# WKV stage: one argument step moved between engines and the Vector engine's round split and reordered

A Trainium2 kernel in raw Bass, reviewed for correctness before it was run.

## The reference

~~~python
import numpy as np
import jax
import jax.numpy as jnp
def _softmax(x, axis=-1):
    return jax.nn.softmax(x, axis=axis)
def _gelu(x):
    return jax.nn.gelu(x, approximate=True)
def _silu(x):
    return jax.nn.silu(x)
def _sigmoid(x):
    return jax.nn.sigmoid(x)
def _layernorm(x, axis=-1, eps=1e-05):
    m = jnp.mean(x, axis=axis, keepdims=True)
    v = jnp.var(x, axis=axis, keepdims=True)
    return (x - m) / jnp.sqrt(v + eps)
def _scatter_add(tgt, idx, src, axis=0):
    return tgt.at[idx].add(src)
def _segment_sum(src, seg, n):
    return jax.ops.segment_sum(src, seg, n)
kernel_name = 'mk_early_fusion_d1_tok_img768_r4_f88055'
def setup_inputs(seed: int=0):
    np.random.seed(seed)
    _w = jnp.asarray
    def _rec_inputs():
        import jax
        import jax.numpy as jnp
        _rk = jax.random.key(seed)
        x = -0.000222058 + 0.999998 * jax.random.normal(jax.random.fold_in(_rk, 1), (8, 3, 64, 64), jnp.float32)
        txt = 0.00457738 + 10 * jax.random.normal(jax.random.fold_in(_rk, 2), (8, 512, 192), jnp.float32)
        return (x, txt)
    x, txt = _rec_inputs()
    def _L0_tok_setup():
        import jax, jax.numpy as jnp
        import numpy as np
        B, C, IMG, P = (128, 3, 64, 16)
        HP = IMG // P
        EMBED = 192
        def dct_basis(N, dtype=jnp.float32):
            n = jnp.arange(N, dtype=dtype)
            k = jnp.arange(N, dtype=dtype)[:, None]
            return 2.0 * jnp.cos(jnp.pi * (2.0 * n + 1.0) * k / (2.0 * N))
        key = jax.random.key(seed)
        k1, k2 = jax.random.split(key)
        x = jax.random.normal(k1, (B, C, IMG, IMG), dtype=jnp.float32)
        W = jax.random.normal(k2, (EMBED, C * P * P), dtype=jnp.float32) / np.sqrt(C * P * P)
        return {'x': x, 'W': W}
    _L0_tok_all = _L0_tok_setup()
    _L0_tok_in = {k: v for k, v in _L0_tok_all.items() if k in ('W',)}
    del _L0_tok_all
    def _L0_attn_setup():
        import jax, jax.numpy as jnp
        import numpy as np
        EPS = 1e-05
        B, T, C = (8, 512, 192)
        H = 4 * C
        LAYER_ID, N_LAYER = (4, 12)
        def _ln(x, w, b):
            mu = x.mean(-1, keepdims=True)
            var = ((x - mu) ** 2).mean(-1, keepdims=True)
            return (x - mu) / jnp.sqrt(var + EPS) * w + b
        def _wkv_scan(w, k, v):
            a0 = jnp.zeros(k.shape[1:], k.dtype)
            b0 = jnp.zeros_like(a0)
            m0 = jnp.full_like(a0, -1e+38)
            def step(carry, kv):
                a, b, m = carry
                kt, vt = kv
                mm = jnp.maximum(m + w, kt)
                e1 = jnp.exp(m + w - mm)
                e2 = jnp.exp(kt - mm)
                return ((e1 * a + e2 * vt, e1 * b + e2, mm), (a, b, m))
            _, (A, Bd, M) = jax.lax.scan(step, (a0, b0, m0), (k, v))
            return (A, Bd, M)
        def bi_wkv(w, u, k, v):
            kt = jnp.swapaxes(k, 0, 1)
            vt = jnp.swapaxes(v, 0, 1)
            af, bf, mf = _wkv_scan(w, kt, vt)
            ab, bb, mb = _wkv_scan(w, kt[::-1], vt[::-1])
            ab, bb, mb = (ab[::-1], bb[::-1], mb[::-1])
            kk = kt + u
            M = jnp.maximum(jnp.maximum(mf, mb), kk)
            ef = jnp.exp(mf - M)
            eb = jnp.exp(mb - M)
            ec = jnp.exp(kk - M)
            y = (ef * af + eb * ab + ec * vt) / (ef * bf + eb * bb + ec)
            return jnp.swapaxes(y, 0, 1)
        key = jax.random.key(seed)
        ks = jax.random.split(key, 9)
        x = jax.random.normal(ks[0], (B, T, C), jnp.float32)
        r01 = LAYER_ID / (N_LAYER - 1)
        h = np.arange(C, dtype=np.float64)
        decay = (-5.0 + 8.0 * (h / (C - 1)) ** (0.7 + 1.3 * r01)).astype(np.float32)
        zigzag = ((np.arange(C) + 1) % 3 - 1).astype(np.float32) * 0.5
        first = (np.float32(np.log(0.3)) + zigzag).astype(np.float32)
        s = 0.02
        return {'x': x, 'ln1_w': jnp.ones((C,), jnp.float32), 'ln1_b': jnp.zeros((C,), jnp.float32), 'ln2_w': jnp.ones((C,), jnp.float32), 'ln2_b': jnp.zeros((C,), jnp.float32), 'decay': jnp.asarray(decay), 'first': jnp.asarray(first), 'Wk_a': s * jax.random.normal(ks[1], (C, C), jnp.float32), 'Wv_a': s * jax.random.normal(ks[2], (C, C), jnp.float32), 'Wr_a': s * jax.random.normal(ks[3], (C, C), jnp.float32), 'Wo_a': s * jax.random.normal(ks[4], (C, C), jnp.float32), 'Wk_f': s * jax.random.normal(ks[5], (H, C), jnp.float32), 'Wv_f': s * jax.random.normal(ks[6], (C, H), jnp.float32), 'Wr_f': s * jax.random.normal(ks[7], (C, C), jnp.float32)}
    _L0_attn_all = _L0_attn_setup()
    _L0_attn_in = {k: v for k, v in _L0_attn_all.items() if k in ('ln1_w', 'ln1_b', 'ln2_w', 'ln2_b', 'decay', 'first', 'Wk_a', 'Wv_a', 'Wr_a', 'Wo_a', 'Wk_f', 'Wv_f', 'Wr_f')}
    del _L0_attn_all
    def _L0_ffn_setup():
        import jax, jax.numpy as jnp
        import numpy as np
        QN, QP = (-8, 7)
        def round_pass(x):
            return x + jax.lax.stop_gradient(jnp.round(x) - x)
        def _quant_act(x, alpha_a):
            a = alpha_a.mean()
            return round_pass(jnp.clip(x / a, QN, QP))
        def _quant_w(w, alpha_w):
            return round_pass(jnp.clip(w / alpha_w[:, None], QN, QP))
        key = jax.random.key(seed)
        ks = jax.random.split(key, 9)
        B, S, D, H = (16, 256, 192, 768)
        def unif(k, shape):
            return jax.random.uniform(k, shape, jnp.float32, 0.02, 0.1)
        return {'x0': jax.random.normal(ks[0], (B, S, D), jnp.float32), 'w1': jax.random.normal(ks[1], (H, D), jnp.float32) * 0.02, 'b1': jax.random.normal(ks[2], (H,), jnp.float32) * 0.02, 'alpha_w1': unif(ks[3], (H,)), 'alpha_a1': unif(ks[4], (D,)), 'w2': jax.random.normal(ks[5], (D, H), jnp.float32) * 0.02, 'b2': jax.random.normal(ks[6], (D,), jnp.float32) * 0.02, 'alpha_w2': unif(ks[7], (D,)), 'alpha_a2': unif(ks[8], (H,))}
    _L0_ffn_all = _L0_ffn_setup()
    _L0_ffn_in = {k: v for k, v in _L0_ffn_all.items() if k in ('w1', 'b1', 'alpha_w1', 'alpha_a1', 'w2', 'b2', 'alpha_w2', 'alpha_a2')}
    del _L0_ffn_all
    return {'x': x, 'txt': txt, 'L0_tok_W': _L0_tok_in['W'], 'L0_attn_ln1_w': _L0_attn_in['ln1_w'], 'L0_attn_ln1_b': _L0_attn_in['ln1_b'], 'L0_attn_ln2_w': _L0_attn_in['ln2_w'], 'L0_attn_ln2_b': _L0_attn_in['ln2_b'], 'L0_attn_decay': _L0_attn_in['decay'], 'L0_attn_first': _L0_attn_in['first'], 'L0_attn_Wk_a': _L0_attn_in['Wk_a'], 'L0_attn_Wv_a': _L0_attn_in['Wv_a'], 'L0_attn_Wr_a': _L0_attn_in['Wr_a'], 'L0_attn_Wo_a': _L0_attn_in['Wo_a'], 'L0_attn_Wk_f': _L0_attn_in['Wk_f'], 'L0_attn_Wv_f': _L0_attn_in['Wv_f'], 'L0_attn_Wr_f': _L0_attn_in['Wr_f'], 'L0_ffn_w1': _L0_ffn_in['w1'], 'L0_ffn_b1': _L0_ffn_in['b1'], 'L0_ffn_alpha_w1': _L0_ffn_in['alpha_w1'], 'L0_ffn_alpha_a1': _L0_ffn_in['alpha_a1'], 'L0_ffn_w2': _L0_ffn_in['w2'], 'L0_ffn_b2': _L0_ffn_in['b2'], 'L0_ffn_alpha_w2': _L0_ffn_in['alpha_w2'], 'L0_ffn_alpha_a2': _L0_ffn_in['alpha_a2']}
def reference(x, txt, L0_tok_W, L0_attn_ln1_w, L0_attn_ln1_b, L0_attn_ln2_w, L0_attn_ln2_b, L0_attn_decay, L0_attn_first, L0_attn_Wk_a, L0_attn_Wv_a, L0_attn_Wr_a, L0_attn_Wo_a, L0_attn_Wk_f, L0_attn_Wv_f, L0_attn_Wr_f, L0_ffn_w1, L0_ffn_b1, L0_ffn_alpha_w1, L0_ffn_alpha_a1, L0_ffn_w2, L0_ffn_b2, L0_ffn_alpha_w2, L0_ffn_alpha_a2):
    import jax
    import jax.numpy as jnp
    def _L0_tok_ref(x, W):
        import jax, jax.numpy as jnp
        import numpy as np
        B, C, IMG, P = (128, 3, 64, 16)
        HP = IMG // P
        EMBED = 192
        def dct_basis(N, dtype=jnp.float32):
            n = jnp.arange(N, dtype=dtype)
            k = jnp.arange(N, dtype=dtype)[:, None]
            return 2.0 * jnp.cos(jnp.pi * (2.0 * n + 1.0) * k / (2.0 * N))
        b = x.shape[0]
        xp = x.reshape(b, C, HP, P, HP, P).transpose(0, 2, 4, 1, 3, 5)
        D = dct_basis(P, xp.dtype)
        y = jnp.einsum('bhwcnm,kn,lm->bhwckl', xp, D, D)
        y = y.reshape(b, HP, HP, C * P * P)
        y = jnp.einsum('bhwf,ef->bhwe', y, W)
        return y.reshape(b, HP * HP, EMBED)
    def _L0_attn_ref(x, ln1_w, ln1_b, ln2_w, ln2_b, decay, first, Wk_a, Wv_a, Wr_a, Wo_a, Wk_f, Wv_f, Wr_f):
        import jax, jax.numpy as jnp
        import numpy as np
        EPS = 1e-05
        B, T, C = (8, 512, 192)
        H = 4 * C
        LAYER_ID, N_LAYER = (4, 12)
        def _ln(x, w, b):
            mu = x.mean(-1, keepdims=True)
            var = ((x - mu) ** 2).mean(-1, keepdims=True)
            return (x - mu) / jnp.sqrt(var + EPS) * w + b
        def _wkv_scan(w, k, v):
            a0 = jnp.zeros(k.shape[1:], k.dtype)
            b0 = jnp.zeros_like(a0)
            m0 = jnp.full_like(a0, -1e+38)
            def step(carry, kv):
                a, b, m = carry
                kt, vt = kv
                mm = jnp.maximum(m + w, kt)
                e1 = jnp.exp(m + w - mm)
                e2 = jnp.exp(kt - mm)
                return ((e1 * a + e2 * vt, e1 * b + e2, mm), (a, b, m))
            _, (A, Bd, M) = jax.lax.scan(step, (a0, b0, m0), (k, v))
            return (A, Bd, M)
        def bi_wkv(w, u, k, v):
            kt = jnp.swapaxes(k, 0, 1)
            vt = jnp.swapaxes(v, 0, 1)
            af, bf, mf = _wkv_scan(w, kt, vt)
            ab, bb, mb = _wkv_scan(w, kt[::-1], vt[::-1])
            ab, bb, mb = (ab[::-1], bb[::-1], mb[::-1])
            kk = kt + u
            M = jnp.maximum(jnp.maximum(mf, mb), kk)
            ef = jnp.exp(mf - M)
            eb = jnp.exp(mb - M)
            ec = jnp.exp(kk - M)
            y = (ef * af + eb * ab + ec * vt) / (ef * bf + eb * bb + ec)
            return jnp.swapaxes(y, 0, 1)
        Bn, Tn, Cn = x.shape
        h = _ln(x, ln1_w, ln1_b)
        k = h @ Wk_a.T
        v = h @ Wv_a.T
        sr = jax.nn.sigmoid(h @ Wr_a.T)
        y = bi_wkv(decay / Tn, first / Tn, k, v)
        x = x + sr * y @ Wo_a.T
        h = _ln(x, ln2_w, ln2_b)
        kf = jnp.square(jax.nn.relu(h @ Wk_f.T))
        x = x + jax.nn.sigmoid(h @ Wr_f.T) * (kf @ Wv_f.T)
        return x
    def _L0_ffn_ref(x0, w1, b1, alpha_w1, alpha_a1, w2, b2, alpha_w2, alpha_a2):
        import jax, jax.numpy as jnp
        import numpy as np
        QN, QP = (-8, 7)
        def round_pass(x):
            return x + jax.lax.stop_gradient(jnp.round(x) - x)
        def _quant_act(x, alpha_a):
            a = alpha_a.mean()
            return round_pass(jnp.clip(x / a, QN, QP))
        def _quant_w(w, alpha_w):
            return round_pass(jnp.clip(w / alpha_w[:, None], QN, QP))
        xq = _quant_act(x0, alpha_a1)
        wq1 = _quant_w(w1, alpha_w1)
        x1 = jnp.einsum('bsd,hd->bsh', xq, wq1)
        x1 = x1 * alpha_w1 * alpha_a1.mean() + b1
        x1 = jax.nn.gelu(x1, approximate=False)
        x1 = jnp.clip(x1, -10.0, 10.0)
        hq = _quant_act(x1, alpha_a2)
        wq2 = _quant_w(w2, alpha_w2)
        x2 = jnp.einsum('bsh,dh->bsd', hq, wq2)
        x2 = x2 * alpha_w2 * alpha_a2.mean() + b2
        return x2
    h = _L0_tok_ref(x, L0_tok_W)
    h = jnp.concatenate([h, txt], axis=1)
    h = h + _L0_attn_ref(_layernorm(h, axis=-1), L0_attn_ln1_w, L0_attn_ln1_b, L0_attn_ln2_w, L0_attn_ln2_b, L0_attn_decay, L0_attn_first, L0_attn_Wk_a, L0_attn_Wv_a, L0_attn_Wr_a, L0_attn_Wo_a, L0_attn_Wk_f, L0_attn_Wv_f, L0_attn_Wr_f)
    h = h + _L0_ffn_ref(_layernorm(h, axis=-1), L0_ffn_w1, L0_ffn_b1, L0_ffn_alpha_w1, L0_ffn_alpha_a1, L0_ffn_w2, L0_ffn_b2, L0_ffn_alpha_w2, L0_ffn_alpha_a2)
    return h
_drawn_inputs = setup_inputs
def setup_inputs(seed=0):
    import zlib
    import numpy as np
    out = dict(_drawn_inputs(seed))
    spreads = {'L0_attn_ln1_w': (1.0, 0.6),
     'L0_attn_ln1_b': (0.0, 0.8),
     'L0_attn_ln2_w': (1.0, 0.6),
     'L0_attn_ln2_b': (0.0, 0.8)}
    factors = {'L0_attn_decay': 8.0,
     'L0_attn_first': 200.0,
     'L0_attn_Wk_a': 8.0,
     'L0_attn_Wv_a': 8.0,
     'L0_attn_Wr_a': 8.0,
     'L0_attn_Wo_a': 8.0,
     'L0_attn_Wk_f': 8.0,
     'L0_attn_Wv_f': 8.0,
     'L0_attn_Wr_f': 8.0,
     'L0_ffn_w1': 8.0,
     'L0_ffn_b1': 37.981,
     'L0_ffn_alpha_w1': 8.0,
     'L0_ffn_w2': 8.0,
     'L0_ffn_b2': 64.0,
     'L0_ffn_alpha_w2': 8.0,
     'L0_ffn_alpha_a2': 200.0}
    for name, (base, spread) in spreads.items():
        noise = np.random.default_rng([zlib.crc32(name.encode()), seed]).standard_normal(out[name].shape)
        drawn = base * np.exp(spread * noise) if base else spread * noise
        out[name] = jnp.asarray(drawn.astype(out[name].dtype))
    for name, factor in factors.items():
        out[name] = (out[name] * factor).astype(out[name].dtype)
    return out
~~~

## The kernel before

This version passed the check below.

Parts that the change does not touch are left out, as marked.

~~~python
from contextlib import ExitStack
import concourse.bass as bass
from concourse import mybir
F32 = mybir.dt.float32
F16 = mybir.dt.float16
BF16 = mybir.dt.bfloat16
ALU = mybir.AluOpType
ACT = mybir.ActivationFunctionType
AX_X = mybir.AxisListType.X
P = 128
B, TXT, C, HID = 8, 512, 192, 768
IMG = 16
T = IMG + TXT
CA, CB = 128, C - 128
PAIRS = B // 2
SLOTS = B + PAIRS
QT = TXT // P
TILES = 1 + B * QT
G = HID // P
EPS = 1e-5
WSCALE = 256.0
MAGIC = 1.5 * 2.0 ** 23
QN, QP = -8.0, 7.0
POOL_SQUARES = (2, 5)
UP_BANK = (2, 3, 4, 5, 0, 1)
CLIP = 10.0
NEG = -1e38
KVR = 3 * C
GB = 3 * CA
PATCHES = P
COLS = {name: i for i, name in enumerate(
    ["ln1_w", "ln1_wb", "ln1_b", "ln1_bb", "ln2_w", "ln2_wb", "ln2_b", "ln2_bb", "decay", "decay_b", "first", "first_b",
     "alpha_w2", "alpha_w2b"])}
NCOL = len(COLS) + 2 * G
ROWS = {"alpha_a2": (0, HID), "alpha_a1": (HID, C), "alpha_w2": (HID + C, C), "b2": (HID + 2 * C, C)}
NROW = HID + 3 * C
def fusion_kernel(nc, txt, xt, kron, tok_w, ident, cols, rows, attn_w, kf_src, rf_src, wo_src, vf_src, w1, w2, out):
    with ExitStack() as ctx:
        def sb(name, shape, dt=F32):
            return ctx.enter_context(nc.sbuf_tensor(name, shape, dt))
        def sem(name):
            return ctx.enter_context(nc.semaphore(name))
        hid = sb("hid", [P, TILES, C])
        x1 = sb("x1", [P, TILES, C])
        k_all = sb("k_all", [P, SLOTS, T])
        v_all = sb("v_all", [P, SLOTS, T])
        r_all = sb("r_all", [P, SLOTS, T])
        id32 = sb("id32", [P, P])
        id16 = sb("id16", [P, P], F16)
# ... lines 50 to 60 left out
        lnw = sb("lnw", [P, 4])
        rate = sb("rate", [P, 2, SLOTS])
        bias = sb("bias", [P, 16])
        aw1c = col[:, len(COLS):len(COLS) + G]
# ... lines 65 to 76 left out
        HI, LO_B, LO_A, SPLIT = 0, C, C + CB, 2 * C
        ARENA = 12688
# ... lines 79 to 100 left out
        W2 = 2 * (T + 1)
        env = [carve(W2) for _ in range(2)]
        sa = carve(W2)
        sbk = carve(W2)
        decay = [carve(2 * T) for _ in range(2)]
        gain = [carve(2 * T) for _ in range(2)]
        peak = [carve(T) for _ in range(2)]
        mix = [carve(3 * T) for _ in range(2)]
        inverse, minus_id = (z[:].rearrange("p q n -> p (q n)")[:, a:a + n] for a, n in ((0, T), (T, P)))
        own_part = z16[:].rearrange("p a n -> p (a n)").bitcast(F32)[:, 0:T]
# ... lines 111 to 131 left out
        psum = ctx.enter_context(nc.psum_tensor("psum", [P, 8, 512], F32))
        bank = [psum[:, i] for i in range(8)]
        TH = T // 2
# ... lines 135 to 148 left out
        k_stored, v_stored, r_stored = sem("k_stored"), sem("v_stored"), sem("r_stored")
        k_copied, env_ready, peak_step, peak_ready, own_arg = (sem(n) for n in ("k_copied", "env_ready", "peak_step", "peak_ready", "own_arg"))
        decay_arg, gain_arg, mix_arg = sem("decay_arg"), sem("gain_arg"), sem("mix_arg")
        decay_exp, gain_exp, mix_exp = sem("decay_exp"), sem("gain_exp"), sem("mix_exp")
        gain_v_ready, sums_b_ready, sums_a_ready = sem("gain_v_ready"), sem("sums_b_ready"), sem("sums_a_ready")
        edges_ready, den_parts, num_parts, own_num = (sem(n) for n in ("edges_ready", "den_parts", "num_parts", "own_num"))
        den_summed, num_summed, den_log, inverse_ready, y_scaled, y_ready = (
            sem(n) for n in ("den_summed", "num_summed", "den_log", "inverse_ready", "y_scaled", "y_ready"))
        ry_ready, attn_done, x2_ready, hx_ready = (sem(n) for n in ("ry_ready", "attn_done", "x2_ready", "hx_ready"))
        z2_ready, z2_turned, hi2_ready, lo2_ready, z16b_ready = (
# ... lines 159 to 178 left out
        def mlp(b, pair=None, odd=0):
            s = Step(b, pair, odd)
            if s.image:
                s.n, s.before, s.par = 1, QT, 1
            elif not (isinstance(b, int) and b == 0):
                s.n, s.before, s.par = b + 1, b * QT + 1, 1 - odd
            s.before_two = QT if isinstance(s.n, int) and s.n == 3 else s.before - 2 * QT
            return s
        def tile(a, t):
            return a[:, bass.ds(t, 1), :].rearrange("p a c -> p (a c)")
        def slot(a, j):
            return a[:, bass.ds(j, 1), :].rearrange("p a t -> p (a t)")
        def excl(buf):
# ... lines 192 to 198 left out
        def at_least(eng, semaphore, value):
            if not isinstance(value, int) or value > 0:
                eng.wait_ge(semaphore, value)
        def twice(ap):
            return bass.AP(ap.tensor, ap.offset, [list(ap.ap[0]), [0, 2], list(ap.ap[1])])
        def halves(ap, n=T):
            return ap.rearrange("p (a n) -> p a n", n=n)
        def img_slots(a):
# ... lines 207 to 209 left out
        def img_b(a):
            return a[:, B:SLOTS, 0:IMG]
        def hold(eng, semaphore, value):
            eng.wait_ge(semaphore, value)
            if not isinstance(value, int):
                eng.sem_inc(held, 1)
        def projection_schedule(eng, round_of):
# ... lines 217 to 226 left out
        def done_pair(now):
            if not now or now.par or (isinstance(now.n, int) and now.n == 0):
                return None
            return PAIRS - 1 if now.image else now.pair - 1
# ... lines 231 to 247 left out
        def wkv_schedule(eng, round_of, before_last=None):
            round_of(0, 0, 2)
            with eng.Fori(0, (SLOTS - 4) // 2) as i:
                round_of(i * 2 + 1, 1, 2)
                round_of(i * 2 + 2, 0, 2)
            for j in range(SLOTS - 3, SLOTS):
                if j == SLOTS - 1 and before_last:
                    before_last()
                round_of(j, j % 2, min(2, SLOTS - 1 - j))
        block = ctx.enter_context(nc.Block())
        @block.sync
        def _(sp):
# ... lines 260 to 273 left out
            sp.wait_ge(text_odd_loaded, PAIRS * 16)
            sp.wait_ge(y_ready, SLOTS)
            for dst, src in ((row, rows.to_broadcast([P, NROW])), (w1_raw, w1), (w2_raw, w2)):
                sp.dma_start(dst, src).then_inc(ffn_loaded, 16)
# ... lines 278 to 288 left out
                store_text(b, b * QT + QT + 1)
            sp.wait_ge(stored, 16 * (B + B))
        @block.gpsimd
        def _(pool):
            nc.gpsimd.memset(minus_half[:], -0.5).then_inc(setup_pool, 1)
            pool.wait_ge(setup_pool, 1)
            def powers(s):
                n = s.n
                var, rs = mv2[:, s.par, 0:s.nt, 1], rs2[:, s.par]
                hold(pool, stats_ready, n + 1)
                nc.gpsimd.tensor_scalar(rs[:, 0, 0:s.nt], var, EPS, None, ALU.add).then_inc(power_step, 1)
                nc.gpsimd.tensor_scalar(rs[:, 1, 0:s.nt], var, 1.0 + EPS, EPS * EPS, ALU.mult, ALU.add).then_inc(power_step, 1)
                pool.wait_ge(power_step, 2 * n + 2)
                nc.gpsimd.tensor_tensor(rs[:, :, 0:s.nt], rs[:, :, 0:s.nt],
                                        minus_half[:].rearrange("p (a n) -> p a n", a=2)[:, :, 0:s.nt], ALU.pow).then_inc(powers_ready, 1)
            powers(Step(0, 0, 0))
            def projection_round(now, then, after):
                if after:
                    powers(after)
                if isinstance(now and now.n, int) and now.n == 1:
                    for i, (scaled, w) in enumerate(((kf_scaled, kf_w), (rf_scaled, rf_w))):
                        pool.wait_ge(mlp_hi_ready, i + 1)
                        for h in range(2):
                            nc.gpsimd.tensor_tensor(w[:, 2 * h + 1], scaled[:, h], w[:, 2 * h], ALU.subtract).then_inc(mlp_split, 1)
            projection_schedule(pool, projection_round)
            def own(j, par):
                if not (isinstance(j, int) and j == 0):
                    hold(pool, num_summed, j)
                nc.gpsimd.tensor_tensor(own_part, halves(mix[par])[:, 2], slot(v_all, j), ALU.mult).then_inc(own_num, 1)
            def arguments(j, par):
                pool.wait_ge(env_ready, j + 1)
                nc.gpsimd.tensor_tensor(halves(decay[par]), excl(env[par]), incl(env[par]), ALU.subtract).then_inc(decay_arg, 1)
                if not (isinstance(j, int) and j < 2):
                    hold(pool, den_parts, j - 1)
                pool.wait_ge(peak_ready, j + 1)
                nc.gpsimd.tensor_tensor(halves(mix[par])[:, 0:2], excl(env[par]), twice(peak[par]), ALU.subtract).then_inc(mix_arg, 1)
            def own_argument(j, par):
                if not (isinstance(j, int) and j < 2):
                    hold(pool, den_summed, j - 1)
                hold(pool, peak_ready, j + 1)
                nc.gpsimd.tensor_tensor(halves(mix[par])[:, 2], slot(k_all, j), peak[par], ALU.subtract).then_inc(own_arg, 1)
            def weighted(j, par):
                pool.wait_ge(mix_exp, j + 1)
                pool.wait_ge(sums_b_ready, j + 1)
                nc.gpsimd.tensor_tensor(excl(sbk), halves(mix[par])[:, 0:2], excl(sbk), ALU.mult).then_inc(den_parts, 1)
            def wkv_round(j, par, ahead):
                weighted(j, par)
                own(j, par)
                if ahead:
                    own_argument(j + 1, 1 - par)
                if ahead == 2:
                    arguments(j + 2, par)
            pool.wait_ge(k_stored, 2 + B + PAIRS)
            pool.wait_ge(v_stored, 2 + B + PAIRS)
            arguments(0, 0)
            own_argument(0, 0)
            arguments(1, 1)
            wkv_schedule(pool, wkv_round)
            def powers2(s):
                hold(pool, stats2_ready, s.n + 1)
                rs = rs2[:, 0, 0, 0:s.nt]
                nc.gpsimd.tensor_scalar(rs, mv2[:, 0, 0:s.nt, 1], EPS, None, ALU.add).then_inc(power2_step, 1)
                pool.wait_ge(power2_step, s.n + 1)
                nc.gpsimd.tensor_tensor(rs, rs, minus_half[:, 0:s.nt], ALU.pow).then_inc(powers2_ready, 1)
            def add_x2(s):
                for q in range(s.nt):
                    nc.gpsimd.tensor_tensor(tile(hid, s.tile + q), tile(hid, s.tile + q), tile(x1, s.tile + q), ALU.add).then_inc(hx_ready, 1)
            def powers3(s, end):
                rs = rs2[:, 1, 0, 0:s.nt]
                hold(pool, stats3_ready, s.n + 1)
                nc.gpsimd.tensor_scalar(rs, mv2[:, 1, 0:s.nt, 1], EPS, None, ALU.add).then_inc(power3_step, 1)
                pool.wait_ge(power3_step, s.n * 2 + 1)
                nc.gpsimd.tensor_tensor(rs, rs, minus_half[:, 0:s.nt], ALU.pow).then_inc(power3_step, 1)
                hold(pool, power3_step, s.n * 2 + 2)
                nc.gpsimd.tensor_scalar(rs, rs, aq[:, 1:2], None, ALU.mult).then_inc(powers3_ready, 1)
                if end:
                    finish(mlp(B - 2, PAIRS - 1, 0))
                hold(pool, xs_ready, s.before + s.nt)
                for q in range(s.nt):
                    nc.gpsimd.tensor_tensor(tile(hid, s.tile + q), tile(hid, s.tile + q), b2s[:], ALU.add).then_inc(h3b_ready, 1)
            def finish(s):
                for q in range(s.nt):
                    pool.wait_ge(y2_ready, s.before + min(s.nt, q // 2 * 2 + 2))
                    hold(pool, h3b_ready, s.before + q + 1)
                    nc.gpsimd.tensor_tensor(tile(hid, s.tile + q), tile(hid, s.tile + q), y2[:, q], ALU.add).then_inc(out_ready, 1)
            def square(s, g):
                pool.wait_ge(kf_relu, s.n * G + g + 1)
                nc.gpsimd.tensor_tensor(kf[:, g, 0:s.nw], kf[:, g, 0:s.nw], kf[:, g, 0:s.nw], ALU.mult).then_inc(kf_ready, 1)
            def round_of(now, last, then):
                end = not (now or then)
                if last:
                    powers3(last, end)
# ... lines 381 to 386 left out
                if last and (then or end):
                    finish(last)
            pool.wait_ge(constants_ready, 1)
            mlp_schedule(pool, round_of)
        @block.vector
        def _(dve):
# ... lines 393 to 398 left out
            V = nc.vector
# ... lines 400 to 419 left out
            for h in range(2):
# ... lines 421 to 423 left out
                settled()
                did(V.tensor_tensor(kvr_w[:, 2 * h + 1], wtmp, kvr_w[:, 2 * h], ALU.subtract))
                settled()
            dve.wait_ge(ident_loaded, 16)
# ... lines 428 to 445 left out
            def image_tokens():
# ... lines 447 to 456 left out
                settled()
                V.tensor_tensor(rf_bias[CB:P], wtmp[CB:P, 0:C], rf_bias[CB:P], ALU.subtract).then_inc(bias_copied, 1)
                dve.wait_ge(bias_copied, 2)
            def write_z(src, s, par, which):
                for q in range(s.nt):
                    ins = V.tensor_scalar(z[:, q], tile(src, s.tile + q), mv2[:, par, q, 0:1], rs2[:, par, which, q:q + 1],
                                          ALU.subtract, ALU.mult)
                return ins
            def low_half(s, halves_, hi, lo):
                dve.wait_ge(hi, s.n + 1)
                h = halves_[:, 0:s.nt]
                V.tensor_tensor(h[:, :, LO_A:SPLIT], z[:, 0:s.nt, 0:CA], h[:, :, 0:CA], ALU.subtract)
                V.tensor_tensor(h[:, :, LO_B:LO_A], z[:, 0:s.nt, CA:C], h[:, :, CA:C], ALU.subtract).then_inc(lo, 1)
            def projection_round(now, then, after):
                if then:
# ... lines 472 to 478 left out
                    dve.wait_ge(vb_done, pair + 1)
                    V.tensor_scalar(v_all[:, bass.ds(pair + B, 1), IMG:T].rearrange("p a t -> p (a t)"), bank[6][:],
                                    1 / WSCALE, bias[:, 4:5], ALU.mult, ALU.add).then_inc(v_stored, 1)
                if then:
                    low_half(then, halves1, hi_ready, lo_ready)
                    for q in range(then.nt):
                        V.tensor_scalar(tile(x1, then.tile + q), tile(hid, then.tile + q), mv2[:, then.par, q, 0:1],
                                        rs2[:, then.par, 0, q:q + 1], ALU.subtract, ALU.mult)
                if now and isinstance(now.n, int) and now.n == 0:
                    image_tokens()
                if now:
                    dve.wait_ge(va_done, now.n + 1)
                    if now.image:
                        V.tensor_scalar(img_slots(v_all), img_cols(bank[3][:, 0:P]), 1 / WSCALE, bias[:, 1:2], ALU.mult, ALU.add).then_inc(v_stored, 1)
                        dve.wait_ge(vb_done, PAIRS + 1)
                        V.tensor_scalar(img_b(v_all), bank[6][:, 0:64].rearrange("p (g t) -> p g t", g=PAIRS),
                                        1 / WSCALE, bias[:, 4:5], ALU.mult, ALU.add).then_inc(v_stored, 1)
                    else:
                        V.tensor_scalar(slot(v_all, now.b)[:, IMG:T], bank[3][:],
                                        1 / WSCALE, bias[:, 1:2], ALU.mult, ALU.add).then_inc(v_stored, 1)
            projection_schedule(dve, projection_round)
            F0, B0 = 1, T + 1
            dve.wait_ge(projected, 1 + B)
            dve.wait_ge(mlp_split, 4)
            for buf, val in ((env[0], NEG), (env[1], NEG), (sa, 0.0), (sbk, 0.0)):
                V.memset(buf[:, 0:1], val).then_inc(edges_ready, 1)
                V.memset(buf[:, 2 * T + 1:2 * T + 2], val).then_inc(edges_ready, 1)
            V.tensor_scalar(minus_id, id32[:], -1.0, None, ALU.mult).then_inc(edges_ready, 1)
            dve.wait_ge(edges_ready, 9)
            dve.wait_ge(k_stored, 2 + B + PAIRS)
            def maxima(j, par):
                wb = rate[:, 0, bass.ds(j, 1)].to_broadcast([P, T])
                V.tensor_tensor_scan(env[par][:, F0:F0 + T], wb, slot(k_all, j), NEG, ALU.add, ALU.max)
                dve.wait_ge(k_copied, j + 1)
                V.tensor_tensor_scan(env[par][:, B0:B0 + T][:, ::-1], wb, gain[par][:, T:2 * T][:, ::-1], NEG, ALU.add, ALU.max).then_inc(env_ready, 1)
            def peaks(j, par):
                u = rate[:, 1, bass.ds(j, 1)]
                k_t = slot(k_all, j)
                dve.wait_ge(env_ready, j + 1)
                V.tensor_tensor(peak[par], env[par][:, 0:T], env[par][:, T + 2:2 * T + 2], ALU.max).then_inc(peak_step, 1)
                dve.wait_ge(peak_step, j + 1)
                V.scalar_tensor_tensor(peak[par], k_t, u, peak[par], ALU.add, ALU.max).then_inc(peak_ready, 1)
            def gain_values(j, par):
                dve.wait_ge(gain_exp, j + 1)
                V.tensor_tensor(halves(gain_v), halves(gain[par]), twice(slot(v_all, j)), ALU.mult).then_inc(gain_v_ready, 1)
            def sums_b(j, par):
                dve.wait_ge(decay_exp, j + 1)
                if not (isinstance(j, int) and j == 0):
                    dve.wait_ge(den_summed, j)
                d, g = halves(decay[par]), halves(gain[par])
                V.tensor_tensor_scan(sbk[:, F0:F0 + T], d[:, 0], g[:, 0], 0.0, ALU.mult, ALU.add)
                V.tensor_tensor_scan(sbk[:, B0:B0 + T][:, ::-1], d[:, 1][:, ::-1], g[:, 1][:, ::-1], 0.0, ALU.mult, ALU.add).then_inc(sums_b_ready, 1)
            def sums_a(j, par):
                d, gv2 = halves(decay[par]), halves(gain_v)
                dve.wait_ge(gain_v_ready, j + 1)
                if not (isinstance(j, int) and j == 0):
                    dve.wait_ge(num_summed, j)
                V.tensor_tensor_scan(sa[:, F0:F0 + T], d[:, 0], gv2[:, 0], 0.0, ALU.mult, ALU.add)
                V.tensor_tensor_scan(sa[:, B0:B0 + T][:, ::-1], d[:, 1][:, ::-1], gv2[:, 1][:, ::-1], 0.0, ALU.mult, ALU.add).then_inc(sums_a_ready, 1)
                dve.wait_ge(sums_a_ready, j + 1)
                dve.wait_ge(mix_exp, j + 1)
                V.tensor_tensor(excl(sa), halves(mix[par])[:, 0:2], excl(sa), ALU.mult).then_inc(num_parts, 1)
            def finish(j):
                dve.wait_ge(inverse_ready, j + 1)
                V.tensor_tensor(den_sum, den_sum, halves(inverse, TH), ALU.mult)
                dve.wait_ge(num_summed, j + 1)
                V.tensor_tensor(halves(inverse, TH), num_sum, halves(inverse, TH), ALU.mult).then_inc(y_scaled, 1)
                dve.wait_ge(y_scaled, j + 1)
                V.scalar_tensor_tensor(halves(slot(k_all, j), TH), den_sum, 2.0, halves(inverse, TH), ALU.subtract, ALU.mult).then_inc(y_ready, 1)
            def wkv_round(j, par, ahead):
                if ahead:
                    peaks(j + 1, 1 - par)
                gain_values(j, par)
                sums_b(j, par)
                if not (isinstance(j, int) and j == 0):
                    finish(j - 1)
                sums_a(j, par)
                if ahead == 2:
                    maxima(j + 2, par)
            def gate_y(s):
                at_least(dve, attn_done, s.n)
                if s.image:
                    for a in range(2):
                        V.scalar_tensor_tensor(img_cols(rya[:, 0:P])[:, a], img_slots(r_all)[:, a], 1.0, img_slots(k_all)[:, a], ALU.add, ALU.mult)
                    V.scalar_tensor_tensor(ryb[:, 0:64].rearrange("p (g t) -> p g t", g=PAIRS), img_b(r_all), 1.0, img_b(k_all), ALU.add, ALU.mult).then_inc(ry_ready, 1)
                else:
                    rows, at = slice(s.half, s.half + CB), s.pair + B
                    V.scalar_tensor_tensor(rya, slot(r_all, s.b)[:, IMG:T], 1.0, slot(k_all, s.b)[:, IMG:T], ALU.add, ALU.mult)
                    V.scalar_tensor_tensor(ryb[rows], slot(r_all, at)[rows, IMG:T], 1.0, slot(k_all, at)[rows, IMG:T],
                                           ALU.add, ALU.mult).then_inc(ry_ready, 1)
            def residual2(s):
                dve.wait_ge(attn_done, s.n + 1)
                for q in range(s.nt):
                    V.scalar_tensor_tensor(tile(x1, s.tile + q), tile_pair(q // 2)[:, q % 2], -0.5,
                                           tile(x1, s.tile + q), ALU.mult, ALU.add).then_inc(x2_ready, 1)
                hold(dve, x2_ready, s.before + s.nt)
                statistics(s, 0, stat2_step, stats2_ready, x1)
            maxima(0, 0)
            peaks(0, 0)
            maxima(1, 1)
            def start_mlps():
                dve.wait_ge(y_ready, B + 1)
                gate_y(mlp(0, 0, 0))
            wkv_schedule(dve, wkv_round, start_mlps)
            residual2(mlp(0, 0, 0))
            finish(SLOTS - 1)
            def normalize2(s):
                at_least(dve, lo2_ready, s.n)
                dve.wait_ge(powers2_ready, s.n + 1)
                write_z(x1, s, 0, 0).then_inc(z2_ready, 1)
            def squares(s, groups):
                for g in groups:
                    dve.wait_ge(kf_relu, s.n * G + g + 1)
                    V.tensor_tensor(kf[:, g, 0:s.nw], kf[:, g, 0:s.nw], kf[:, g, 0:s.nw], ALU.mult).then_inc(kf_ready, 1)
            def gate(s, q):
                dve.wait_ge(gate_tanh, s.before + q + 1)
                V.scalar_tensor_tensor(gv[:, q % 2], th[:, q % 2], 1.0, bank[2 + q % 2][:, 0:C], ALU.add, ALU.mult).then_inc(gated, 1)
            def residual3(s, q):
                dve.wait_ge(gated, s.before + q + 1)
                dve.wait_ge(hx_ready, s.before + q + 1)
                V.scalar_tensor_tensor(tile(hid, s.tile + q), gv[:, q % 2], 0.5, tile(hid, s.tile + q), ALU.mult, ALU.add).then_inc(h3_ready, 1)
            def statistics3(s, q):
                hold(dve, h3_ready, s.before + q + 1)
                V.bn_stats(st[:, 1, q], tile(hid, s.tile + q)).then_inc(stat3_step, 1)
                if q == s.nt - 1:
                    hold(dve, stat3_step, s.before + s.nt)
                    for t in range(s.nt):
                        ins = V.bn_aggr(mv2[:, 1, t], st[:, 1, t])
                    ins.then_inc(stats3_ready, 1)
            def quantize_x(s):
                dve.wait_ge(powers3_ready, s.n + 1)
                for q in range(s.nt):
                    V.tensor_scalar(xs[:, q], tile(hid, s.tile + q), mv2[:, 1, q, 0:1], rs2[:, 1, 0, q:q + 1],
                                    ALU.subtract, ALU.mult).then_inc(xs_ready, 1)
                dve.wait_ge(xs_ready, s.before + s.nt)
                V.tensor_scalar(xs[:, 0:s.nt], xs[:, 0:s.nt], QP, QN, ALU.min, ALU.max).then_inc(xs_clipped, 1)
                dve.wait_ge(xs_clipped, s.n + 1)
                at_least(dve, xq_turned, s.n)
                V.tensor_scalar(xq[:, 0:s.nt], xs[:, 0:s.nt], MAGIC, MAGIC, ALU.add, ALU.subtract).then_inc(xq_ready, 1)
            def turned(s):
                dve.wait_ge(xq_turned, s.n + 1)
                at_least(dve, up_done, s.n * G)
                ps = bank[1][:].bitcast(BF16).rearrange("p (a n) -> p a n", a=2)
                V.tensor_copy(xqt[:, 0, 0:s.nw], ps[:, 0, 0:s.nw])
                V.tensor_copy(xqt[0:CB, 1, 0:s.nw], ps[0:CB, 1, 0:s.nw]).then_inc(xqt_ready, 1)
            def quantize(dst, raw, inv):
                did(V.tensor_tensor(raw, raw, inv, ALU.mult))
                settled()
                did(V.tensor_scalar(raw, raw, QP, QN, ALU.min, ALU.max))
                settled()
                did(V.tensor_scalar(dst, raw, MAGIC, MAGIC, ALU.add, ALU.subtract))
            def prepare_ffn_1():
                dve.wait_ge(ffn_loaded, 16 * 3)
# ... lines 632 to 635 left out
            def prepare_scales():
# ... lines 637 to 649 left out
                settled()
                did(V.scalar_tensor_tensor(aq[:, 6:7], aq[:, 3:4], -CLIP, aq[:, 7:8], ALU.mult, ALU.max))
                settled()
                did(V.tensor_scalar(aq[:, 4:5], aq[:, 6:7], QP, None, ALU.min))
                did(V.tensor_scalar(aq[:, 5:6], aq[:, 6:7], -1.0, QN, ALU.mult, ALU.max))
                settled()
            def scale_hidden(s, pair):
# ... lines 657 to 659 left out
            def round_hidden(s, pair):
                g = 2 * pair
                dve.wait_ge(ge_scaled, s.n * (G // 2) + pair + 1)
                V.tensor_scalar(ge[:, g:g + 2, 0:s.nw], ge[:, g:g + 2, 0:s.nw], aq[:, 5:6], MAGIC, ALU.max, ALU.add).then_inc(ge_rounded, 1)
            def scaled_out(s):
                at_least(dve, out_ready, s.before)
# ... lines 666 to 669 left out
            def round_of(now, last, then):
# ... lines 671 to 715 left out
                if last:
                    scaled_out(last)
            dve.wait_ge(y_ready, SLOTS)
            mlp_schedule(dve, round_of)
        @block.scalar
        def _(act):
            A = nc.scalar
# ... lines 723 to 745 left out
            def projection_round(now, then, after):
# ... lines 747 to 749 left out
                if pair is not None:
                    hold(act, kb_done, pair + 1)
                    store(slot(k_all, pair + B)[:, IMG:T], bank[5][:], ACT.Identity, 3, k_stored)
                    hold(act, projected, pair * 2 + 2)
                    store(slot(r_all, pair + B)[:, IMG:T], bank[7][:], ACT.Tanh, 13, r_stored)
                if now:
                    hold(act, ka_done, now.n + 1)
                    if now.image:
                        store(img_slots(k_all), img_cols(bank[2][:, 0:P]), ACT.Identity, 0, k_stored)
                    else:
                        store(slot(k_all, now.b)[:, IMG:T], bank[2][:], ACT.Identity, 0, k_stored)
                if then:
                    if not now:
                        act.wait_ge(constants_ready, 1)
                    take_turned(then, z16s[then.par], z_turned, z16_ready)
                if now:
# ... lines 766 to 768 left out
                    else:
                        store(slot(r_all, now.b)[:, IMG:T], bank[4][:], ACT.Tanh, 12, r_stored)
                if now and isinstance(now.n, int) and now.n == 0:
                    split_mlp_weights()
                if now and now.image:
                    act.wait_ge(kb_done, PAIRS + 1)
                    store(img_b(k_all), bank[5][:, 0:64].rearrange("p (g t) -> p g t", g=PAIRS), ACT.Identity, 3, k_stored)
                    act.wait_ge(projected, B + 1)
                    store(img_b(r_all), bank[7][:, 0:64].rearrange("p (g t) -> p g t", g=PAIRS), ACT.Tanh, 13, r_stored)
# ... lines 778 to 782 left out
            def mixes(j, par):
                act.wait_ge(mix_arg, j + 1)
                A.activation(mix[par][:, 0:2 * T], mix[par][:, 0:2 * T], ACT.Exp)
                act.wait_ge(own_arg, j + 1)
                A.activation(mix[par][:, 2 * T:3 * T], mix[par][:, 2 * T:3 * T], ACT.Exp, bias=rate[:, 1, bass.ds(j, 1)]).then_inc(mix_exp, 1)
            def gains(j, par):
                act.wait_ge(gain_arg, j + 1)
                A.activation(halves(gain[par], TH), gain_args, ACT.Exp).then_inc(gain_exp, 1)
            def invert(j):
                act.wait_ge(den_summed, j + 1)
                if not (isinstance(j, int) and j == 0):
                    act.wait_ge(y_ready, j)
                A.activation(halves(inverse, TH), den_sum, ACT.Ln).then_inc(den_log, 1)
                act.wait_ge(den_log, j + 1)
                A.activation(inverse, inverse, ACT.Exp, scale=-1.0).then_inc(inverse_ready, 1)
            def copy_k(j, par):
                if not (isinstance(j, int) and j < 2):
                    hold(act, gain_v_ready, j - 1)
                    hold(act, sums_b_ready, j - 1)
                A.activation(gain[par][:, T:2 * T], slot(k_all, j), ACT.Copy).then_inc(k_copied, 1)
            def wkv_round(j, par, ahead):
                if not (isinstance(j, int) and j == 0):
                    invert(j - 1)
                if ahead:
                    decays(j + 1, 1 - par)
                if ahead == 2:
                    copy_k(j + 2, par)
                if ahead:
                    gains(j + 1, 1 - par)
                    mixes(j + 1, 1 - par)
# ... lines 813 to 821 left out
            wkv_schedule(act, wkv_round)
            invert(SLOTS - 1)
            def relus(s):
                at_least(act, gate_done, s.before)
# ... lines 826 to 828 left out
            def gate(s, q):
                act.wait_ge(gate_done, s.before + q + 1)
                at_least(act, gated, s.before + max(q - 1, 0))
                A.activation(th[:, q % 2], bank[2 + q % 2][:, 256:256 + C], ACT.Tanh, scale=0.5 / WSCALE).then_inc(gate_tanh, 1)
            def gelus(s):
# ... lines 834 to 857 left out
            act.preload_act_table_set("gelu_and_others")
            act.wait_ge(y_ready, SLOTS)
            z16s = (z16, z16_odd2)
            act.wait_ge(inv_spread, 1)
# ... lines 862 to 865 left out
        def _(pe):
# ... lines 867 to 904 left out
            def project_a(s, j, stored, done):
                if s.image:
                    pe.wait_ge(stored, 3 * PAIRS - 1)
                elif s.par:
                    pe.wait_ge(stored, s.pair * 3 + 1)
                elif not (isinstance(s.pair, int) and s.pair == 0):
                    pe.wait_ge(stored, s.pair * 3 - 1)
                group(bank[2 + j][:, 0:s.nw], kvr_w, slice(j * CA, (j + 1) * CA), z16s[s.par], slice(0, s.nw)).then_inc(done, 1)
            def projection_round(now, then, after):
# ... lines 914 to 922 left out
                if now:
                    project_a(now, 2, r_stored, ra_done)
                if now and isinstance(now.n, int) and now.n == 0:
                    image_tokens()
                if now:
# ... lines 928 to 942 left out
            def gain_arguments(j, par):
                hold(pe, env_ready, j + 1)
                if not (isinstance(j, int) and j == 0):
                    hold(pe, gain_exp, j)
                for i in range(4):
                    at = i % 2 * TH
                    pe.matmul(gain_args[:, i], id32[:], gain[par][:, T + at:T + at + TH], start=True, stop=False)
                    mm = pe.matmul(gain_args[:, i], minus_id[:], incl(env[par])[:, i // 2, at:at + TH], start=False, stop=True)
                mm.then_inc(gain_arg, 1)
            def summed(dst, states, own, done):
# ... lines 953 to 957 left out
            def sums(j, par):
                hold(pe, den_parts, j + 1)
                if not (isinstance(j, int) and j == 0):
                    hold(pe, y_ready, j)
                summed(den_sum, sbk, mix[par][:, 2 * T:3 * T], den_summed)
                hold(pe, own_num, j + 1)
                hold(pe, num_parts, j + 1)
                summed(num_sum, sa, own_part, num_summed)
            def wkv_round(j, par, ahead):
                sums(j, par)
                if ahead == 2:
                    gain_arguments(j + 2, par)
            def attention_out(s):
                pe.wait_ge(ry_ready, s.n + 1)
                if not (isinstance(s.n, int) and s.n < 3):
                    pe.wait_ge(y2_ready, s.before_two)
                if s.image:
# ... lines 975 to 989 left out
            def start_mlps():
                pe.wait_ge(gain_exp, SLOTS)
                attention_out(mlp(0, 0, 0))
            wkv_schedule(pe, wkv_round, start_mlps)
# ... lines 994 to 998 left out
            def squared_in(s):
                pe.wait_ge(z16b_ready, s.n + 1)
                for g in range(G):
                    if g < 2:
                        if isinstance(s.n, int) and s.n < 2:
                            pe.wait_ge(inv_copied, 2)
                        else:
# ... lines 1006 to 1009 left out
            def gated_out(s, last):
# ... lines 1011 to 1013 left out
                for q in range(s.nt):
                    cols = slice(q * P, (q + 1) * P)
                    at_least(pe, gated, s.before + max(q - 1, 0))
                    ps = bank[2 + q % 2]
                    for g in range(G):
# ... lines 1019 to 1054 left out
            def round_of(now, last, then):
# ... lines 1056 to 1070 left out
                if last:
                    down(last, then)
            pe.wait_ge(y_ready, SLOTS)
            for g in range(G):
                pe.matmul(inv_psum[:, g * P:(g + 1) * P], inverses[:, g:g + 1].to_broadcast([P, P]), id32[:], start=True, stop=True)
# ... lines 1076 to 1080 left out
def kernel(**inputs):
# ... lines 1082 to 1108 left out
    args = {n: nc.dram_tensor(n, x.shape, mybir.dt.from_np(x.dtype), kind="ExternalInput").ap() for n, x in arrays.items()}
    out = nc.dram_tensor("out", (B, T, C), F32, kind="ExternalOutput").ap()
# ... lines 1111 to 1113 left out
~~~

## The change

The change takes the subtraction `k - peak` for the token's own term off the Pool engine and gives it to the Vector engine, so that Pool's round holds only the weighted sums, the own product and the wide argument subtractions. On the Vector engine, `peaks`, `finish` and the tail of `sums_a` are each split in two. Independent work is placed between each producer and its dependent second half, so that the waits on `peak_step`, `y_scaled`, `sums_a_ready` and `mix_exp` cost less. The arithmetic and the semaphore counts stay as they were.

~~~diff
--- before.py
+++ after.py
@@ -321,28 +321,20 @@
                 if not (isinstance(j, int) and j < 2):
                     hold(pool, den_parts, j - 1)
                 pool.wait_ge(peak_ready, j + 1)
                 nc.gpsimd.tensor_tensor(halves(mix[par])[:, 0:2], excl(env[par]), twice(peak[par]), ALU.subtract).then_inc(mix_arg, 1)
-            def own_argument(j, par):
-                if not (isinstance(j, int) and j < 2):
-                    hold(pool, den_summed, j - 1)
-                hold(pool, peak_ready, j + 1)
-                nc.gpsimd.tensor_tensor(halves(mix[par])[:, 2], slot(k_all, j), peak[par], ALU.subtract).then_inc(own_arg, 1)
             def weighted(j, par):
                 pool.wait_ge(mix_exp, j + 1)
                 pool.wait_ge(sums_b_ready, j + 1)
                 nc.gpsimd.tensor_tensor(excl(sbk), halves(mix[par])[:, 0:2], excl(sbk), ALU.mult).then_inc(den_parts, 1)
             def wkv_round(j, par, ahead):
                 weighted(j, par)
                 own(j, par)
-                if ahead:
-                    own_argument(j + 1, 1 - par)
                 if ahead == 2:
                     arguments(j + 2, par)
             pool.wait_ge(k_stored, 2 + B + PAIRS)
             pool.wait_ge(v_stored, 2 + B + PAIRS)
             arguments(0, 0)
-            own_argument(0, 0)
             arguments(1, 1)
             wkv_schedule(pool, wkv_round)
             def powers2(s):
                 hold(pool, stats2_ready, s.n + 1)
@@ -511,14 +503,20 @@
                 V.tensor_tensor_scan(env[par][:, F0:F0 + T], wb, slot(k_all, j), NEG, ALU.add, ALU.max)
                 dve.wait_ge(k_copied, j + 1)
                 V.tensor_tensor_scan(env[par][:, B0:B0 + T][:, ::-1], wb, gain[par][:, T:2 * T][:, ::-1], NEG, ALU.add, ALU.max).then_inc(env_ready, 1)
             def peaks(j, par):
+                dve.wait_ge(env_ready, j + 1)
+                V.tensor_tensor(peak[par], env[par][:, 0:T], env[par][:, T + 2:2 * T + 2], ALU.max).then_inc(peak_step, 1)
+            def peaks_2(j, par):
                 u = rate[:, 1, bass.ds(j, 1)]
                 k_t = slot(k_all, j)
-                dve.wait_ge(env_ready, j + 1)
-                V.tensor_tensor(peak[par], env[par][:, 0:T], env[par][:, T + 2:2 * T + 2], ALU.max).then_inc(peak_step, 1)
                 dve.wait_ge(peak_step, j + 1)
                 V.scalar_tensor_tensor(peak[par], k_t, u, peak[par], ALU.add, ALU.max).then_inc(peak_ready, 1)
+            def own_argument(j, par):
+                if not (isinstance(j, int) and j < 2):
+                    dve.wait_ge(den_summed, j - 1)
+                dve.wait_ge(peak_ready, j + 1)
+                V.tensor_tensor(halves(mix[par])[:, 2], slot(k_all, j), peak[par], ALU.subtract).then_inc(own_arg, 1)
             def gain_values(j, par):
                 dve.wait_ge(gain_exp, j + 1)
                 V.tensor_tensor(halves(gain_v), halves(gain[par]), twice(slot(v_all, j)), ALU.mult).then_inc(gain_v_ready, 1)
             def sums_b(j, par):
@@ -534,28 +532,37 @@
                 if not (isinstance(j, int) and j == 0):
                     dve.wait_ge(num_summed, j)
                 V.tensor_tensor_scan(sa[:, F0:F0 + T], d[:, 0], gv2[:, 0], 0.0, ALU.mult, ALU.add)
                 V.tensor_tensor_scan(sa[:, B0:B0 + T][:, ::-1], d[:, 1][:, ::-1], gv2[:, 1][:, ::-1], 0.0, ALU.mult, ALU.add).then_inc(sums_a_ready, 1)
+            def weighted(j, par):
                 dve.wait_ge(sums_a_ready, j + 1)
                 dve.wait_ge(mix_exp, j + 1)
                 V.tensor_tensor(excl(sa), halves(mix[par])[:, 0:2], excl(sa), ALU.mult).then_inc(num_parts, 1)
             def finish(j):
                 dve.wait_ge(inverse_ready, j + 1)
                 V.tensor_tensor(den_sum, den_sum, halves(inverse, TH), ALU.mult)
                 dve.wait_ge(num_summed, j + 1)
                 V.tensor_tensor(halves(inverse, TH), num_sum, halves(inverse, TH), ALU.mult).then_inc(y_scaled, 1)
+            def finish_2(j):
                 dve.wait_ge(y_scaled, j + 1)
                 V.scalar_tensor_tensor(halves(slot(k_all, j), TH), den_sum, 2.0, halves(inverse, TH), ALU.subtract, ALU.mult).then_inc(y_ready, 1)
             def wkv_round(j, par, ahead):
                 if ahead:
                     peaks(j + 1, 1 - par)
                 gain_values(j, par)
+                if ahead:
+                    peaks_2(j + 1, 1 - par)
                 sums_b(j, par)
                 if not (isinstance(j, int) and j == 0):
                     finish(j - 1)
+                if ahead:
+                    own_argument(j + 1, 1 - par)
+                if not (isinstance(j, int) and j == 0):
+                    finish_2(j - 1)
                 sums_a(j, par)
                 if ahead == 2:
                     maxima(j + 2, par)
+                weighted(j, par)
             def gate_y(s):
                 at_least(dve, attn_done, s.n)
                 if s.image:
                     for a in range(2):
@@ -574,15 +581,18 @@
                 hold(dve, x2_ready, s.before + s.nt)
                 statistics(s, 0, stat2_step, stats2_ready, x1)
             maxima(0, 0)
             peaks(0, 0)
+            peaks_2(0, 0)
+            own_argument(0, 0)
             maxima(1, 1)
             def start_mlps():
                 dve.wait_ge(y_ready, B + 1)
                 gate_y(mlp(0, 0, 0))
             wkv_schedule(dve, wkv_round, start_mlps)
             residual2(mlp(0, 0, 0))
             finish(SLOTS - 1)
+            finish_2(SLOTS - 1)
             def normalize2(s):
                 at_least(dve, lo2_ready, s.n)
                 dve.wait_ge(powers2_ready, s.n + 1)
                 write_z(x1, s, 0, 0).then_inc(z2_ready, 1)
~~~

## The check

The check is the build for the chip, then a run in the instruction-level simulator with its race detector on. The run must end, and the outputs must be finite and agree with the reference within bounds. The ways it can end:

A. it passes
B. a data race: two accesses to the same memory (SBUF, PSUM or DRAM) that nothing orders, a PSUM bank conflict among them
C. a semaphore race: a wait that different increments can meet, or an increment or clear that is not ordered with a wait and can change what the wait sees
D. deadlock or hang: instructions wait on each other for ever, whether the build finds the cycle, the simulator stops, or the run times out
E. NaN or inf turns up in an output or on the way
F. wrong values: finite, but they differ from the reference by more than the check allows
G. a read of memory that was never written or still holds another tile's data, or an access out of bounds
H. the build refuses the kernel: no space, an operand or instruction that the hardware rules do not allow, or a check of the builder such as low-precision accumulation
I. the chip stops the program with an error

## The review, before the run

**Own part of `mix` (new writer: DVE).** `own_argument(j+1, 1-par)` overwrites `mix[1-par][2T:3T]`, which slot j-1 used.
- PE's denominator read is covered by `dve.wait_ge(den_summed, j - 1)` with its argument shifted by one.
- Pool's `own(j-1)` read used to be ordered by Pool's own wait, `hold(pool, num_summed, j)` in `own(j)`. It is now covered by `dve.wait_ge(num_summed, j + 1)` in `finish(j-1)`, because PE holds `own_num` before it sums the numerator.
- In trip 0 `mix[1]` is fresh. Safe.

**First two thirds of `mix`.** DVE's `weighted(j)` now follows `maxima(j+2)`, so `env_ready` no longer tells Pool that this read is over. Pool's write in `arguments(j+2)` also waits `peak_ready >= j+3`. That increment comes from `peaks_2(j+2)` in DVE round j+1, after `weighted(j)`. Safe.

**`decay`, `sa`, `sbk`.** `sums_a(j)` still precedes `maxima(j+2)`, so `env_ready` protects `decay[par]`. `sa` waits `num_summed`, and `sbk` waits `den_summed`. Safe.

**`peak`.** `peaks(j+1)` overwrites slot j-1's peak. Pool's read of that peak is finished because `weighted(j-1)` waited `mix_exp >= j` at the end of the previous round. Safe.

**`den_sum`, `num_sum`, `inverse`.** `finish_2` still waits `y_scaled`. PE does not overwrite the sums before `y_ready`. `own_argument` in between touches none of them. Safe.

**Counts.** `own_arg` rises once in the prologue and once in each of the 11 rounds with `ahead`, which makes 12 = SLOTS. `peak_step`, `peak_ready`, `y_scaled`, `y_ready` and `num_parts` also total 12.

**Deadlock.** `peaks_2(j+1)` now sits behind `gain_exp >= j+1`. That comes from ACT's previous round and PE's round j-2, and neither needs `peak_ready` of j+1. `maxima(j+2)` needs `copy_k(j+2)`, which needs `gain_v_ready` and `sums_b_ready` of round j, both issued earlier on DVE. No cycle.

**`env` (least trusted).** `maxima(j+2, par)` overwrites `env[par]`, which slot j's readers used. On other engines those readers are PE's `gain_arguments(j)` and two Pool subtractions in `arguments(j)`. The second of these, which raises `mix_arg`, reads `excl(env[par])`.

Before the change, `dve.wait_ge(mix_exp, j + 1)` stood ahead of `maxima`, and `mix_exp` follows `mix_arg`. That wait now lives in `weighted`, after `maxima`.

For j >= 1 another path remains. `sums_a(j)` waits `num_summed >= j`, hence `own_num >= j`, hence Pool's `own(j-1)`, which follows `arguments(j)` in Pool's program.

For j = 0 every such wait is skipped by `if not (isinstance(j, int) and j == 0)` or `j < 2`. From `maxima(0, 0)` on, and apart from `k_copied` up to 2, DVE's waits before `maxima(2, 0)` are:
- `env_ready`, `peak_step`, `peak_ready` and `gain_v_ready`, which are its own;
- `gain_exp >= 1`, which covers PE's read;
- `decay_exp >= 1`, which covers only Pool's first subtraction.

The first scan then writes `env[0][:, 1:T+1]`. Pool's `mix_arg` subtraction of slot 0 reads columns 0..T-1 of that buffer. `dve.wait_ge(k_copied, j + 1)` would help through ACT order, but it stands after this first scan and protects only the backward scan.

An order could still come from ACT's prologue, which is not shown. It would exist if `mixes(0)` preceded `gains(0)` or `copy_k(1)` there. The round's own order is decays, copy_k, gains, mixes, so `mixes` most likely comes last and gives no order. In time Pool probably finishes early, so the values would be right, but a detector that follows ordering would report the pair.

**Shapes and numerics.** The moved operands are [128, T] fp32 in SBUF starting at partition 0, and the formulas are unchanged. DVE's setup waits (`projected`, `mlp_split`, `k_stored`) are at least as strong as Pool's were for this arena region.

Chances: A 0.27, B 0.63, C 0.02, D 0.03, E 0.005, F 0.02, G 0.01, H 0.01, I 0.005.

Forecast: B

## The result

The version failed with a data race.

~~~text
RaceCondition: Single-core race (core 0)
WRITE(arena) without proper synchronization with prior op READ(arena) which is Pool instruction #39, but this WRITE is only synchronized with Pool instructions through #38.
Prior Instruction I-220 :  PL TensorTensor wait:S[peak_ready]>=1 out=[dt.float32@arena_set+9512:[[12688, 128], [1, 1056]]] in=[dt.float32@arena_set:[[12688, 128], [530, 2], [1, 528]], dt.float32@arena_set+8456:[[12688, 128], [0, 2], [1, 528]]] op=AluOpType.subtract  update:S[mix_arg]++1
Current Instruction I-1181 : DVE TensorScalarPtr out=[dt.float32@arena_set+1:[[12688, 128], [1, 528]]] in=[dt.float32@rate_set+2:[[24, 128], [0, 528]], -100000000000000000000000000000000000000, dt.float32@k_all_set+1056:[[6336, 128], [1, 528]]] op0=AluOpType.add reverse0=False op1=AluOpType.max reverse1=False apply_transpose=False is_tensor_scalar_addr=False is_scalar_tensor_tensor=True is_tensor_tensor_scan=True negate_second_output=False 
~~~

## The repair

A later version passed the same check. Against the failing version:

~~~diff
--- before.py
+++ after.py
@@ -494,18 +494,20 @@
             dve.wait_ge(mlp_split, 4)
             for buf, val in ((env[0], NEG), (env[1], NEG), (sa, 0.0), (sbk, 0.0)):
                 V.memset(buf[:, 0:1], val).then_inc(edges_ready, 1)
                 V.memset(buf[:, 2 * T + 1:2 * T + 2], val).then_inc(edges_ready, 1)
             V.tensor_scalar(minus_id, id32[:], -1.0, None, ALU.mult).then_inc(edges_ready, 1)
             dve.wait_ge(edges_ready, 9)
             dve.wait_ge(k_stored, 2 + B + PAIRS)
             def maxima(j, par):
                 wb = rate[:, 0, bass.ds(j, 1)].to_broadcast([P, T])
+                if not (isinstance(j, int) and j < 2):
+                    dve.wait_ge(mix_arg, j - 1)
                 V.tensor_tensor_scan(env[par][:, F0:F0 + T], wb, slot(k_all, j), NEG, ALU.add, ALU.max)
                 dve.wait_ge(k_copied, j + 1)
                 V.tensor_tensor_scan(env[par][:, B0:B0 + T][:, ::-1], wb, gain[par][:, T:2 * T][:, ::-1], NEG, ALU.add, ALU.max).then_inc(env_ready, 1)
             def peaks(j, par):
                 dve.wait_ge(env_ready, j + 1)
                 V.tensor_tensor(peak[par], env[par][:, 0:T], env[par][:, T + 2:2 * T + 2], ALU.max).then_inc(peak_step, 1)
             def peaks_2(j, par):
                 u = rate[:, 1, bass.ds(j, 1)]
                 k_t = slot(k_all, j)
~~~

## Why

**The two instructions.** The Pool read has `wait:S[peak_ready]>=1` and `update:S[mix_arg]++1`, so it is the second subtraction of `arguments(0, 0)`. Its first input starts at arena offset 0 with pattern `[530, 2], [1, 528]`, which is `excl(env[0])`: columns 0..527 and 530..1057.

The DVE write is a scan whose last input is `k_all_set+1056`. With T = 528 that is slot 2, and `rate_set+2` agrees. The output starts at arena column 1, which is `F0`. So it is the forward scan of `maxima(2, 0)`, called from `wkv_round(0, 0, 2)`. It writes columns 1..528 of `env[0]`, and the two accesses share columns 1..527.

**What used to order them.** Before the change, `sums_a(j)` held `dve.wait_ge(mix_exp, j + 1)`, and `maxima(j + 2, par)` came after it. ACT raises `mix_exp` in `mixes`, after `act.wait_ge(mix_arg, j + 1)`. So DVE could not reach `maxima(2, 0)` until Pool's `mix_arg` subtraction of slot 0 was done.

The change moved that wait into `weighted`, and the round now calls `weighted(j, par)` after `maxima(j + 2, par)`.

**What is left in round 0.** From `maxima(0, 0)` up to `maxima(2, 0)`, DVE waits on these:
- `env_ready`, `peak_step`, `peak_ready` and `gain_v_ready`, which DVE raises itself;
- `k_copied` up to 2, in `maxima(0, 0)` and `maxima(1, 1)`;
- `gain_exp >= 1`, which covers PE's read of `env[0]`;
- `decay_exp >= 1`, which should cover Pool's first subtraction, the one that raises `decay_arg`.

The waits on `den_summed` and `num_summed` are skipped by the tests `j == 0` and `j < 2`. The tool's text agrees: Pool is known "through #38", and the read is "#39". That #38 is the `decay_arg` subtraction follows from Pool's code order; the message does not name it. Whatever order ACT's prologue gives, the message shows that it does not reach #39.

**Later trips.** For j >= 1, `finish(j-1)` and `sums_a(j)` wait for `num_summed >= j`. PE raises that after `hold(pe, own_num, j + 1)` in its round j-1. Pool's `own(j-1)` follows `arguments(j)` in Pool's order. By this count only the first round lost its order. The tool's text shows one report, so no run confirms that.

**The repair.** Two lines do it: `if not (isinstance(j, int) and j < 2):` and `dve.wait_ge(mix_arg, j - 1)` at the head of `maxima`. Only Pool's `arguments` raises `mix_arg` in the code shown, once per slot in slot order. A count of j-1 therefore means that slots 0..j-2 have been read, and j-2 is the slot whose `env[par]` is about to be overwritten. For `maxima(2, 0)` this is `mix_arg >= 1`, exactly the missing edge. The skip for slots 0 and 1 is right, because both `env` buffers are fresh then.

This cures the fault, since it makes the writer wait for the reader. It adds no cycle. `arguments(j-2)` needs nothing later than `peak_ready >= j-1`, and DVE raises that in round j-3 (in the prologue for j = 2), while `maxima(j)` runs in round j-2. The later version passed.

**What has no part in it.** The repair leaves `own_argument` on DVE and keeps the splits into `peaks_2`, `finish_2` and `weighted`. The new place of `weighted` matters to this race only because the wait went with it.

**Not settled.** No run shows whether the values would have come out wrong without the race detector.

## On a chip

It could do harm: nothing in the code stops DVE from overwriting `env[0]` while Pool still reads it, and part of slot 0's mix weights could then be formed from slot 2's maxima, and nothing in the code shown would report it. The Trainium skill's page "Trainium Architecture — The Big Picture" calls unsynchronised access to the same memory by two engines a real hazard. Pool's read has several DVE instructions of lead, so it may often win in time, but no run on a chip is shown.

## The review in hindsight

The forecast was right in both cause and place. The deciding step was to ask, for `env[par]`, which wait still stood between Pool's `mix_arg` read and `maxima` after `dve.wait_ge(mix_exp, j + 1)` had moved. It then evaluated the skip conditions at j = 0 apart from the other trips. That gave exactly the pair the tool reported: the forward scan of `maxima(2, 0)` against the second subtraction of `arguments(0, 0)`.

The one open point was ACT's prologue. The review argued from the round's order of decays, copies, gains and mixes that it would give no order, and the message bears that out. Its remark that Pool "probably finishes early, so the values would be right" is a guess about timing that nothing shown tests.

## What to carry to other kernels

A wait often orders more than the instruction below it: when a wait moves later in an engine's program, list every read and write it passes and ask which accesses on other engines were finished only because of that wait. Work out the first trip separately, since conditions such as `j == 0` or `j < 2` drop the waits that cover the steady state by another route. Where a buffer is written again, check each engine that read it: a direct wait on that engine's last read, counted for the slot that used the buffer before, keeps the order when other waits in the writer's round move.
